# A change to a kernel

A Trainium2 kernel in raw Bass. Each change is traced through the code before it is run; then its result is given, and at the end why.

## The inputs

From the reference program:

~~~python
kernel_name = 'mk_conv_attn_hybrid_d4_conv_nchw256_r4_8990c9'
~~~

The reference program's inputs, by name, type and shape:

~~~text
x: float32 [32, 64, 16, 16]
L0_conv_dw0_w: float32 [64, 1, 3, 3]
L0_conv_dw0_s: float32 [64]
L0_conv_dw0_b: float32 [64]
L0_conv_f0_w1: float32 [128, 64, 1, 1]
L0_conv_f0_s1: float32 [128]
L0_conv_f0_b1: float32 [128]
L0_conv_f0_w2: float32 [64, 128, 1, 1]
L0_conv_f0_s2: float32 [64]
L0_conv_f0_b2: float32 [64]
L0_conv_wq: float32 [64, 64]
L0_conv_wkv: float32 [128, 64]
L0_conv_pos: float32 [1, 49, 64]
L0_conv_scale_p: float32 [1, 1, 64]
L0_conv_dwc_w: float32 [16, 1, 5, 5]
L0_conv_dwc_b: float32 [16]
L0_conv_proj_w: float32 [64, 64]
L0_conv_proj_b: float32 [64]
L0_conv_dw1_w: float32 [64, 1, 3, 3]
L0_conv_dw1_s: float32 [64]
L0_conv_dw1_b: float32 [64]
L0_conv_f1_w1: float32 [128, 64, 1, 1]
L0_conv_f1_s1: float32 [128]
L0_conv_f1_b1: float32 [128]
L0_conv_f1_w2: float32 [64, 128, 1, 1]
L0_conv_f1_s2: float32 [64]
L0_conv_f1_b2: float32 [64]
L1_conv_fc1_w: float32 [16, 64]
L1_conv_ln_g: float32 [16]
L1_conv_ln_b: float32 [16]
L1_conv_fc2_w: float32 [64, 16]
L1_conv_x_weight: float32 [1]
L2_attn_W_x: float32 [128, 64]
L2_attn_b_x: float32 [128]
L2_attn_W_slice: float32 [16, 16]
L2_attn_b_slice: float32 [16]
L2_attn_W_temp: float32 [1, 16]
L2_attn_b_temp: float32 [1]
L2_attn_W_out: float32 [64, 128]
L2_attn_b_out: float32 [64]
L2_ffn_U_i: float32 [64, 64]
L2_ffn_V_i: float32 [64, 64]
L2_ffn_b_i: float32 [64]
L2_ffn_U_f: float32 [64, 64]
L2_ffn_V_f: float32 [64, 64]
L2_ffn_b_f: float32 [64]
L2_ffn_U_c: float32 [64, 64]
L2_ffn_V_c: float32 [64, 64]
L2_ffn_b_c: float32 [64]
L2_ffn_U_o: float32 [64, 64]
L2_ffn_V_o: float32 [64, 64]
L2_ffn_b_o: float32 [64]
L3_attn_q_weight: float32 [64, 64]
L3_ffn_gate_w: float32 [64, 16]
L3_ffn_gate_b: float32 [16]
L3_ffn_w1: float32 [16, 64, 128]
L3_ffn_w2: float32 [16, 64, 128]
L3_ffn_w3: float32 [16, 128, 64]
~~~

## The kernel

This version passes the check below. Parts that the changes do not touch are left out, as marked.

~~~python
from contextlib import ExitStack
import numpy as np
import concourse.bass as bass
from concourse import mybir
ALU = mybir.AluOpType
ACT = mybir.ActivationFunctionType
AXX = mybir.AxisListType.X
F32 = mybir.dt.float32
F16 = mybir.dt.float16
BF16 = mybir.dt.bfloat16
P = 128
C = 64
B = 32
HB = B // 2
# ... lines 15 to 17 left out
TW = 512
# ... lines 19 to 30 left out
LAYOUT = {
    "conv0": dict(ident=128, dw0_w=9, dw0_s=1, dw0_b=1, f0_w1=256, f0_s1=1, f0_b1=1, f0_w2=256, f0_s2=1,
                  f0_b2=1),
    "attn": dict(wq=128, wk=128, wv=128, scale=128, pos=128, toep=16 * 128, dwc_b=1, proj=128, proj_b=1,
                 headmask=128, headind=8, slots=2),
    "rest": dict(dw1_w=9, dw1_s=1, dw1_b=1, f1_w1=256, f1_s1=1, f1_b1=1, f1_w2=256, f1_s2=1, f1_b2=1,
                 center=128, mean=128, pair=128, fold=128, group16=128, fc1=32, ln_g=32, ln_b=32, fc2=128,
                 x_weight=1, eps5=1, lstm_half=1, w_x=256, b_x=1, b_x_row=256, w_slice=128, b_slice=1, w_temp=128, b_temp=1,
# ... lines 39 to 62 left out
def conv_ffn_stage(nc, m, layer, out, stats=None):
# ... lines 64 to 67 left out
    with ExitStack() as c:
# ... lines 69 to 139 left out
        def _(act):
# ... lines 141 to 147 left out
            with act.Fori(0, TILES // 2) as i:
                for k in range(2):
# ... lines 150 to 152 left out
                    act.activation(y[:, k, :], m.bank[k][:], ACT.Identity, bias=dw_b[:, 0:1]).then_inc(y_ready, 1)
                for k in range(2):
                    t = 2 * i + k
                    for h in range(2):
                        act.wait_ge(up_done, 2 * t + h + 1)
                        act.activation(hid[:, k, h, :], m.bank[2 + 2 * k + h][:], ACT.Relu, bias=b1[:, 0:1],
                                       scale=s1[:, 0:1]).then_inc(hid_ready, 1)
                for k in range(2):
                    t = 2 * i + k
                    act.wait_ge(down_done, t + 1)
                    act.activation(branch[:, k, :], m.bank[6 + k][:], ACT.Identity, bias=b2[:, 0:1],
                                   scale=s2[:, 0:1]).then_inc(branch_ready, 1)
        @block.vector
        def _(dve):
# ... lines 167 to 175 left out
            for q in range(9):
                dve.tensor_scalar(diag[:, q, :], p["ident"], taps[:, q:q + 1], None, ALU.mult)\
# ... lines 178 to 195 left out
def attention_stage(nc, m, x2):
# ... lines 197 to 201 left out
    with ExitStack() as c:
# ... lines 203 to 208 left out
        bias = sb("bias", [P, 1])
# ... lines 210 to 222 left out
        names = ("ready0 act_ready0 zeroed ind xw_ready qkv_done base_ready sqa_ready cube_ready s2_ready "
                 "sqb_ready s6_ready root_ready inv_ready factor_ready kq_ready v_ready kv_done kvm_ready "
# ... lines 225 to 228 left out
        bank = m.bank
# ... lines 230 to 233 left out
        def _(pool):
            pool.sem_inc(s["out_ready"], 1)
            pool.memset(xw[:], 0.0).then_inc(s["zeroed"], 1)
            pool.memset(valz[:], 0.0).then_inc(s["zeroed"], 1)
            pool.wait_ge(s["zeroed"], 2)
# ... lines 239 to 257 left out
        def _(pe):
# ... lines 259 to 275 left out
            def kv_and_turn(i, n):
# ... lines 277 to 282 left out
                pe.transpose(bank[5][:, 0:P], kq[:, g % 2, 1, u * P:(u + 1) * P], p["ident"])\
# ... lines 284 to 294 left out
            pe.wait_ge(s["inv_ready"], 4)
# ... lines 296 to 299 left out
            with pe.Fori(0, TILES // 2) as i:
# ... lines 301 to 324 left out
                for j, (u0, nu) in enumerate(chunks):
                    for u in range(nu):
                        mm = pe.transpose(bank[yt_bank[j]][:, u * P:(u + 1) * P], ysum[:, u0 + u, :], p["ident"])
# ... lines 328 to 336 left out
        def _(act):
# ... lines 338 to 341 left out
            act.activation(sc[:, 0, :], p["scale"], ACT.Abs).then_inc(s["act_ready0"], 1)
            act.wait_ge(s["act_ready0"], 1)
            act.activation(sc[:, 1, :], sc[:, 0, :], ACT.Exp, scale=-1.0).then_inc(s["act_ready0"], 1)
            act.wait_ge(s["act_ready0"], 2)
            act.activation(sc[:, 2, :], sc[:, 1, :], ACT.Ln, bias=1.0).then_inc(s["act_ready0"], 1)
            act.activation(sc[:, 3, :], p["scale"], ACT.Relu).then_inc(s["act_ready0"], 1)
            act.wait_ge(s["ready0"], 1)
            act.activation(bias[:], bank[7][:, 0:1], ACT.Identity, bias=p["proj_b"][:, 0:1])\
               .then_inc(s["act_ready0"], 1)
            act.activation(sc[:, 0, 0:1], sc[:, 3, 0:1], ACT.Sqrt).then_inc(s["act_ready0"], 1)
# ... lines 352 to 372 left out
            def root(i, g):
                act.wait_ge(s["s2_ready"], 6 * i + g + 1)
                act.wait_ge(s["s6_ready"], 6 * i + g + 1)
                act.activation(roots[:], norms[:], ACT.Sqrt).then_inc(s["root_ready"], 1)
            act.wait_ge(s["ind"], U)
            with act.Fori(0, TILES // 2) as i:
# ... lines 379 to 398 left out
                for j, (u0, nu) in enumerate(chunks):
                    act.wait_ge(s["proj_done"], 5 * i + j + 1)
                    act.activation(proj[:, u0 * P:(u0 + nu) * P], bank[proj_bank[j]][:, 0:nu * P], ACT.Identity,
                                   bias=bias[:, 0:1]).then_inc(s["proj_ready"], 1)
        @block.vector
        def _(dve):
# ... lines 405 to 409 left out
            dve.tensor_tensor(inv_sc[:], sc[:, 2, :], sc[:, 3, :], ALU.add).then_inc(s["inv_ready"], 1)
            dve.wait_ge(s["inv_ready"], 1)
            dve.reciprocal(inv_sc[:], inv_sc[:]).then_inc(s["inv_ready"], 1)
            dve.wait_ge(s["inv_ready"], 2)
            dve.tensor_tensor(wq[:], p["wq"], inv_sc[:], ALU.mult)
            dve.tensor_tensor(wk[:], p["wk"], inv_sc[:], ALU.mult)
            dve.tensor_tensor(pos[:], p["pos"], inv_sc[:], ALU.mult).then_inc(s["inv_ready"], 1)
            dve.tensor_scalar(floor[:], inv_sc[:], 1e-6, None, ALU.mult).then_inc(s["inv_ready"], 1)
            dve.wait_ge(s["inv_ready"], 4)
# ... lines 419 to 422 left out
            def base_of(i, g):
# ... lines 424 to 427 left out
                dve.tensor_tensor(b[:, 0], kps, over3(pos[:]), ALU.add).then_inc(s["inv_ready"], 1)
                dve.scalar_tensor_tensor(b[:, 1], qps, 0.0, over3(floor[:]), ALU.max, ALU.add)
                dve.wait_ge(s["inv_ready"], 6 * i + g + 5)
# ... lines 431 to 440 left out
            def normalise(i, g):
                dve.wait_ge(s["root_ready"], 6 * i + g + 1)
                dve.reciprocal(factor[:, 0, :], roots[:, 1, :]).then_inc(s["factor_ready"], 1)
# ... lines 444 to 464 left out
            def divide(i, g):
# ... lines 466 to 469 left out
                dve.reciprocal(den[:, 1], den[:, 0]).then_inc(s["den_ready"], 1)
# ... lines 471 to 501 left out
def whiten_stage(nc, m):
    p = m.par
    with ExitStack() as c:
# ... lines 505 to 525 left out
        ga, bias = sb("ga", [P, HB]), sb("bias", [P, HB])
        mat = sb("mat", [P, 4, P])
        names = ("dve_step act_step st_ready pair_done var_ready std_ready sums_ready fold_done mu_ready xm_done "
                 "xv_ready fc1_done hvar_ready hstd_ready hrelu_ready turn_done ht_ready fc2_done sig_ready "
                 "centre_ready xc_ready xt_done xt_ready gram_done tile_gram mask_ready folded trace_in trace_done "
# ... lines 531 to 534 left out
        bank = m.bank
        @block.tensor
        def _(pe):
            pe.sem_inc(s["app_done"], 1)
            pe.sem_inc(s["tile_gram"], 1)
            pe.sem_inc(s["xt_done"], 1)
# ... lines 541 to 548 left out
            pe.transpose(bank[2][0:2 * HD, 0:HB], h[:, 7, :], p["ident"][0:HB, 0:HB]).then_inc(s["turn_done"], 1)
# ... lines 550 to 553 left out
            with pe.Fori(0, TILES // 2) as i:
                for k in range(2):
# ... lines 556 to 558 left out
                    for q in range(4):
                        mm = pe.transpose(bank[5 + k][:, q * P:(q + 1) * P], xc[:, k, q * P:(q + 1) * P], p["ident"])
                    mm.then_inc(s["xt_done"], 1)
# ... lines 562 to 592 left out
        def _(act):
            act.sem_inc(s["xc_ready"], 4)
            act.wait_ge(s["var_ready"], 1)
            act.activation(a[:], gvar[:], ACT.Sqrt).then_inc(s["std_ready"], 1)
            act.wait_ge(s["xm_done"], 1)
            act.activation(scal[:, 0:1], bank[3][:, 0:1], ACT.Sqrt).then_inc(s["scale_ready"], 1)
            act.wait_ge(s["hvar_ready"], 1)
            act.activation(hs[:, 2, :], hs[:, 1, :], ACT.Sqrt).then_inc(s["hstd_ready"], 1)
# ... lines 601 to 604 left out
            with act.Fori(0, TILES // 2) as i:
                for k in range(2):
                    t = 2 * i + k
                    act.wait_ge(s["xt_done"], 2 * i + 1)
                    for q in range(2):
                        n = 2 * t + q
                        act.activation(xc[:, k, q * HW:(q + 1) * HW], m.xa[:, bass.ds(n * HW, HW)], ACT.Identity,
                                       scale=a[:, bass.ds(n, 1)], bias=bc[:, bass.ds(n, 1)])\
                           .then_inc(s["xc_ready"], 1)
        @block.vector
        def _(dve):
# ... lines 616 to 637 left out
            dve.wait_ge(s["std_ready"], 1)
            link(dve.reciprocal(a[:], a[:]))
# ... lines 640 to 663 left out
            link(dve.reciprocal(hs[:, 3, :], hs[:, 2, :]))
# ... lines 665 to 670 left out
            with dve.Fori(0, TILES // 2) as i:
                for k in range(2):
                    t = 2 * i + k
                    dve.wait_ge(s["xt_done"], t + 2)
# ... lines 675 to 677 left out
            link(dve.reciprocal(scal[:, 3:4], scal[:, 0:1]))
# ... lines 679 to 692 left out
            link(dve.scalar_tensor_tensor(sigma[:], p["ident"], 1.0 / (B * HW), sigma[:], ALU.mult, ALU.add))
            link(dve.tensor_tensor(pw[:, 3, :], sigma[:], p["ident"], ALU.mult))
            dve.tensor_reduce(sums[:, 2:3], pw[:, 3, :], AXX, ALU.add).then_inc(s["trace_in"], 1)
            dve.wait_ge(s["trace_done"], 1)
            link(dve.reciprocal(scal[:, 6:7], bank[1][:, 0:1]))
            link(dve.tensor_scalar(sigma[:], sigma[:], scal[:, 6:7], None, ALU.mult))
            link(dve.tensor_scalar(pw[:, 3, :], sigma[:], 1.5, None, ALU.mult))
            dve.scalar_tensor_tensor(pw[:, 0, :], p["ident"], -0.5, pw[:, 3, :], ALU.mult, ALU.add)\
# ... lines 701 to 711 left out
            link(dve.tensor_tensor(bias[:], gate[:], b[:], ALU.mult))
            dve.wait_ge(s["wb_done"], 1)
            link(dve.tensor_tensor(bias[:], bias[:], bank[0][:, 0:HB], ALU.add))
            dve.sem_inc(s["b_ready"], 1)
            def matrix(n, k):
                dve.tensor_scalar(mat[:, k, :], wP[:], a[:, bass.ds(n, 1)], None, ALU.mult).then_inc(s["scaled"], 1)
                dve.wait_ge(s["scaled"], n + 1)
                dve.scalar_tensor_tensor(mat[:, k, :], p["ident"], ga[:, bass.ds(n, 1)], mat[:, k, :],
                                         ALU.mult, ALU.add).then_inc(s["mat_ready"], 1)
            dve.wait_ge(s["wp_ready"], 1)
            with dve.Fori(0, HB // 4) as i:
# ... lines 723 to 725 left out
                for k in range(4):
# ... lines 727 to 729 left out
                    dve.scalar_tensor_tensor(x, bank[k + 1][:, 0:HW], bias[:, bass.ds(n, 1)], x, ALU.add, ALU.add)\
                       .then_inc(s["out_ready"], 1)
def slice_attention_stage(nc, m):
    p = m.par
    LOG_NEG_LOG_EPS = float(np.log(-np.log(np.float32(1e-6)), dtype=np.float32))
    with ExitStack() as c:
        def sb(name, shape, dt=F32):
            return c.enter_context(nc.sbuf_tensor(f"sl_{name}", shape, dt))
        b_slice = sb("b_slice", [P, 1])
        sq, std, xn = sb("sq", [P, 2, TW]), sb("std", [P, 2, TW]), sb("xn", [P, 2, TW])
        xps = sb("xps", [P, 2, TW])
        clip, logit = sb("clip", [P, 2, TW]), sb("logit", [P, 2, TW])
        negmax = sb("negmax", [P, 2, 2])
        ex = sb("ex", [P, 2, 2, TW])
        tot, f = sb("tot", [P, 2, 4]), sb("f", [P, 4, 4])
# ... lines 745 to 752 stand in the diff
        block = c.enter_context(nc.Block())
        bank = m.bank
        XP, LG, TM = (4, 7), (2, 0), (3, 1)
        @block.tensor
        def _(pe):
            pe.sem_inc(s["xpt_done"], 1)
            pe.sem_inc(s["gt_done"], 1)
            pe.sem_inc(s["o_done"], 1)
            pe.sem_inc(s["lt_done"], 1)
            with pe.Fori(0, TILES // 2) as i:
                pe.wait_ge(s["out_ready"], 2 * i + 1)
                pe.wait_ge(s["logit_ready"], 4 * i + 1)
                for k in range(2):
                    pe.matmul(bank[k][:], p["center"], tile_of(m.xa, 2 * i + k), start=True, stop=True)\
                      .then_inc(s["centred"], 1)
                for k in range(2):
                    pe.wait_ge(s["sq_ready"], 2 * i + k + 1)
                    pe.matmul(bank[2 + k][:], p["mean"], sq[:, k, :], start=True, stop=True)\
                      .then_inc(s["var_done"], 1)
                for k in range(2):
                    t = 2 * i + k
                    pe.wait_ge(s["xn_ready"], 2 * i + 2)
                    for h in range(2):
                        pe.wait_ge(s["xps_ready"], 2 * t + 1)
                        pe.wait_ge(s["gtm_ready"], 2 * i + 1)
                        pe.wait_ge(s["bm_ready"], 2 * i + 1)
                        pe.matmul(bank[XP[h]][:], p["w_x"][:, h * P:(h + 1) * P], xn[:, k, :],
                                  start=True, stop=True).then_inc(s["xp_done"], 1)
                    pe.wait_ge(s["xpt_ready"], 2 * t + 1)
                    pe.wait_ge(s["et_ready"], 4 * i + 1)
                    for q in range(4):
                        mm = pe.matmul(bank[5 + q // 2][:, (q % 2) * 2 * P:(q % 2 + 1) * 2 * P],
                                       xn[:, k, q * P:(q + 1) * P], p["w_x"], start=True, stop=True)
                        if q % 2:
                            mm.then_inc(s["xpt_done"], 1)
                    for h in range(2):
                        pe.wait_ge(s["xps_ready"], 2 * t + h + 2)
                        pe.wait_ge(s["logit_ready"], 2 * t + 1)
                        pe.matmul(bank[TM[h]][:], p["w_temp"], xps[:, h, :], start=True, stop=True)
                        pe.matmul(bank[LG[h]][:], p["w_slice"], xps[:, h, :], start=True, stop=True)\
                          .then_inc(s["lt_done"], 1)
                for k in range(2):
                    t = 2 * i + k
                    pe.wait_ge(s["xpt_ready"], 4 * i + 5)
                    pe.wait_ge(s["et_ready"], 2 * t + 1)
                    for h in range(2):
                        pe.wait_ge(s["ex_ready"], 4 * t + 2 * h + 3)
                        for q in range(4):
                            mm = pe.transpose(bank[5 + h][:, q * P:(q + 1) * P], ex[:, k, h, q * P:(q + 1) * P],
                                              p["ident"])
                        mm.then_inc(s["et_done"], 1)
# ... lines 804 to 813 left out
                    pe.wait_ge(s["bm_ready"], t + 1)
                    for n in range(4):
                        mm = pe.matmul(bank[7][:, n * P:(n + 1) * P], gtm[:, n, :],
                                       p["w_out"][:, (n // 2) * P:(n // 2 + 1) * P], start=True, stop=True)
                    mm.then_inc(s["b_done"], 1)
                    pe.wait_ge(s["bm_ready"], t + 2)
                    pe.wait_ge(s["out_ready"], t + 1)
                    pe.wait_ge(s["logit_ready"], 4 * i + 5)
                    for b in range(2):
                        for h in range(2):
                            mm = pe.matmul(bank[2][:, b * HW:(b + 1) * HW], bm[:, 2 * h + b, :],
                                           ex[:, k, h, b * HW:(b + 1) * HW], start=(h == 0), stop=(h == 1))
                    mm.then_inc(s["o_done"], 1)
        @block.scalar
        def _(act):
# ... lines 829 to 835 stand in the diff
                    act.wait_ge(s["centred"], 2 * i + k + 1)
# ... lines 837 to 844 stand in the diff
                        act.wait_ge(s["xp_done"], 2 * t + h + 1)
# ... lines 846 to 851 stand in the diff
                        for b in range(2):
                            act.activation(ex[:, k, h, b * HW:(b + 1) * HW], logit[:, h, b * HW:(b + 1) * HW],
                                           ACT.Exp, bias=negmax[:, h, b:b + 1],
                                           accum_out=tot[:, k, 2 * h + b:2 * h + b + 1]).then_inc(s["ex_ready"], 1)
                for k in range(2):
                    t = 2 * i + k
                    for h in range(2):
                        act.wait_ge(s["et_done"], 2 * t + h + 1)
                        act.wait_ge(s["gt_done"], t + 1)
                        act.activation(et[:, h, :], bank[5 + h][:], ACT.Copy).then_inc(s["et_ready"], 1)
        @block.vector
        def _(dve):
            dve.sem_inc(s["xpt_ready"], 1)
            dve.sem_inc(s["bm_ready"], 1)
            dve.sem_inc(s["gtm_ready"], 1)
            dve.sem_inc(s["logit_ready"], 1)
            dve.sem_inc(s["out_ready"], 1)
            dve.tensor_scalar(b_slice[:], p["b_slice"], LOG_NEG_LOG_EPS, None, ALU.subtract).then_inc(s["bs_ready"], 1)
            dve.wait_ge(s["bs_ready"], 1)
            with dve.Fori(0, TILES // 2) as i:
# ... lines 872 to 879 stand in the diff
                    t = 2 * i + k
                    for j in range(2):
                        dve.wait_ge(s["xpt_done"], 2 * t + j + 2)
                        if k == 0:
                            dve.wait_ge(s["gt_done"], 2 * i + 1)
                        dve.tensor_tensor(xpt[:, k, 2 * j:2 * j + 2, :],
                                          bank[5 + j][:].rearrange("p (q n) -> p q n", q=2),
                                          p["b_x_row"].unsqueeze(1).broadcast_to([P, 2, 2 * P]), ALU.add)\
                           .then_inc(s["xpt_ready"], 1)
                    for h in range(2):
                        n = 2 * t + h
                        dve.wait_ge(s["lt_done"], n + 2)
                        dve.tensor_scalar(clip[:, h, :], bank[TM[h]][:], p["b_temp"][:, 0:1], 0.4, ALU.add, ALU.min)\
                           .then_inc(s["clip1"], 1)
# ... lines 894 to 902 stand in the diff
                        dve.wait_ge(s["logit_ready"], n + 2)
                        dve.tensor_reduce(negmax[:, h, :], logit[:, h, :].rearrange("p (b n) -> p b n", b=2),
                                          AXX, ALU.max).then_inc(s["max_ready"], 1)
                        dve.wait_ge(s["max_ready"], n + 1)
                        dve.tensor_scalar(negmax[:, h, :], negmax[:, h, :], -1.0, None, ALU.mult)\
                           .then_inc(s["negmax_ready"], 1)
                for k in range(2):
                    t = 2 * i + k
                    dve.wait_ge(s["ex_ready"], 4 * t + 5)
                    dve.reciprocal(f[:, 0, :], tot[:, k, :]).then_inc(s["f_step"], 1)
                    dve.wait_ge(s["f_step"], 5 * t + 1)
                    dve.tensor_tensor(f[:, 1, :], tot[:, k, :], f[:, 0, :], ALU.mult).then_inc(s["f_step"], 1)
                    dve.wait_ge(s["f_step"], 5 * t + 2)
                    dve.tensor_scalar(f[:, 1, :], f[:, 1, :], 1e-5, None, ALU.add).then_inc(s["f_step"], 1)
                    dve.wait_ge(s["f_step"], 5 * t + 3)
                    dve.reciprocal(f[:, 2, :], f[:, 1, :]).then_inc(s["f_step"], 1)
# ... lines 919 to 935 left out
def lstm_stage(nc, m):
    p = m.par
    STEPS = 8
    CH = STEPS * HB
    SC = 2.0 ** 12
    with ExitStack() as c:
        def sb(name, shape, dt=F32):
            return c.enter_context(nc.sbuf_tensor(f"ls_{name}", shape, dt))
        xn = sb("xn", [P, COLS + CH])
        hs = sb("hs", [P, COLS])
        sq, std = sb("sq", [P, 4, TW]), sb("std", [P, 4, TW])
        u = sb("u", [P, 3, P])
        bias = sb("bias", [P, P])
        vs, rest = sb("vs", [P, 3, P]), sb("rest", [P, 3, P])
        vp = [sb(f"v{k}", [P, 3, P], BF16) for k in range(3)]
        gates, ig, cell, hc, tc = (sb("gates", [P, 3, HB]), sb("ig", [P, HB]), sb("cell", [P, HB]),
# ... lines 952 to 958 stand in the diff
        s = {n: sem(n) for n in names}
        block = c.enter_context(nc.Block())
        bank = m.bank
        xn_bt = xn[:, 0:COLS].rearrange("p (t b) -> p b t", b=HB)
        hs_bt = hs[:].rearrange("p (t b) -> p b t", b=HB)
        xa_bt = m.xa[:].rearrange("p (b t) -> p b t", b=HB)
        @block.tensor
        def _(pe):
            pe.sem_inc(s["var_done"], 1)
            with pe.Fori(0, TILES // 4) as i:
                for k in range(4):
                    pe.wait_ge(s["xn_ready"], 4 * i + 1)
                    pe.matmul(bank[k][:], p["center"], tile_of(m.xa, 4 * i + k), start=True, stop=True)\
                      .then_inc(s["centred"], 1)
                for k in range(4):
                    pe.wait_ge(s["sq_ready"], 4 * i + k + 1)
                    pe.matmul(bank[4 + k][:], p["mean"], sq[:, k, :], start=True, stop=True)\
                      .then_inc(s["var_done"], 1)
            def prepare(chunk, b, part):
                if part == 0:
                    pe.matmul(bank[b][:, 0:3 * CH], bias[0:3, :], p["gate_sel"][0:3, :], start=True, stop=False,
# ... lines 980 to 984 left out
            pe.wait_ge(s["xn_ready"], TILES + 1)
            pe.wait_ge(s["u_ready"], 1)
            pe.wait_ge(s["zeros"], 1)
            for part in range(4):
                prepare(0, 0, part)
            with pe.Fori(0, HW // (2 * STEPS)) as i:
                for b in range(2):
                    for q in range(STEPS):
                        t = 2 * STEPS * i + STEPS * b + q
                        pe.wait_ge(s["h1_ready"], t + 1)
                        for part in range(3):
                            for g in range(3):
                                o = bank[b][:, (3 * q + g) * HB:(3 * q + g + 1) * HB]
                                pe.matmul(o, vp[part][:, g, :], h1[:], start=False, stop=False,
                                          skip_group_check=True)
                        pe.wait_ge(s["h2_ready"], t + 1)
                        for part in range(2):
                            for g in range(3):
                                o = bank[b][:, (3 * q + g) * HB:(3 * q + g + 1) * HB]
                                mm = pe.matmul(o, vp[part][:, g, :], h2[:], start=False, stop=(part == 1),
                                               skip_group_check=True)
                        mm.then_inc(s["z_done"], 1)
                        if q < 4:
# ... lines 1008 to 1014 stand in the diff
                    act.wait_ge(s["centred"], 4 * i + k + 1)
                    act.wait_ge(s["var_done"], 4 * i + 1)
                    act.activation(sq[:, k, :], bank[k][:], ACT.Square).then_inc(s["sq_ready"], 1)
# ... lines 1018 to 1025 stand in the diff
                for b in range(2):
                    for q in range(STEPS):
                        t = 2 * STEPS * i + STEPS * b + q
                        act.wait_ge(s["z_done"], t + 1)
                        act.activation(gates[:], bank[b][:, 3 * q * HB:3 * (q + 1) * HB].rearrange(
                            "p (g b) -> p g b", g=3), ACT.Tanh).then_inc(s["gates_ready"], 1)
                        act.wait_ge(s["cell_ready"], t + 1)
                        act.activation(tc[:], cell[:], ACT.Tanh).then_inc(s["tc_ready"], 1)
        @block.vector
        def _(dve):
            dve.sem_inc(s["xn_ready"], 1)
            count = [0]
            def link(ins):
                count[0] += 1
                ins.then_inc(s["w_step"], 1)
                dve.wait_ge(s["w_step"], count[0])
# ... lines 1042 to 1045 left out
            link(dve.tensor_scalar(bias[0:3, :], p["lstm_b"][0:3, :], p["lstm_half"][0:3, :], None, ALU.mult))
            link(dve.tensor_copy(vp[0][:], vs[:]))
            link(dve.tensor_tensor(rest[:], vs[:], vp[0][:], ALU.subtract))
            link(dve.tensor_copy(vp[1][:], rest[:]))
            link(dve.tensor_tensor(vs[:], rest[:], vp[1][:], ALU.subtract))
            dve.tensor_copy(vp[2][:], vs[:])
            dve.memset(xn[:, COLS:COLS + CH], 0.0)
            dve.memset(hc[:], 0.0)
            dve.memset(h1[:], 0.0)
            link(dve.memset(h2[:], 0.0))
            dve.sem_inc(s["u_ready"], 1)
            dve.sem_inc(s["zeros"], 1)
            dve.sem_inc(s["h1_ready"], 1)
            dve.sem_inc(s["h2_ready"], 1)
            dve.sem_inc(s["hc_ready"], 1)
            with dve.Fori(0, TILES // 4) as i:
# ... lines 1062 to 1069 stand in the diff
            with dve.Fori(0, HW // (2 * STEPS)) as i:
                for b in range(2):
                    for q in range(STEPS):
                        t = 2 * STEPS * i + STEPS * b + q
                        dve.wait_ge(s["gates_ready"], t + 1)
                        dve.scalar_tensor_tensor(ig[:], gates[:, 0, :], 1.0, gates[:, 1, :], ALU.add, ALU.mult)\
                           .then_inc(s["ig_ready"], 1)
                        dve.wait_ge(s["ig_ready"], t + 1)
                        dve.wait_ge(s["hc_ready"], t + 1)
                        dve.scalar_tensor_tensor(cell[:], ig[:], 0.5, hc[:], ALU.mult, ALU.add)\
                           .then_inc(s["cell_ready"], 1)
                        dve.tensor_scalar(og[:], gates[:, 2, :], SC / 2, SC / 2, ALU.mult, ALU.add)\
                           .then_inc(s["og_ready"], 1)
                        dve.wait_ge(s["og_ready"], t + 1)
                        dve.wait_ge(s["tc_ready"], t + 1)
# ... lines 1085 to 1087 left out
                        dve.wait_ge(s["h32_ready"], t + 1)
                        dve.tensor_tensor(h2[:], h32, h1[:], ALU.subtract).then_inc(s["h2_ready"], 1)
                        dve.scalar_tensor_tensor(hc[:], h32, 1.0 / SC, cell[:], ALU.mult, ALU.mult)\
                           .then_inc(s["hc_ready"], 1)
                    t0 = 2 * STEPS * i + STEPS * b
                    x = xa_bt[:, :, bass.ds(t0, STEPS)]
                    dve.scalar_tensor_tensor(x, hs_bt[:, :, bass.ds(t0, STEPS)], 1.0 / SC, x, ALU.mult, ALU.add)\
                       .then_inc(s["out_ready"], 1)
def sigmoid_attention_stage(nc, m):
    p = m.par
    with ExitStack() as c:
        def sb(name, shape, dt=F32):
            return c.enter_context(nc.sbuf_tensor(f"sg_{name}", shape, dt))
        sem = c.enter_context(StageSemaphores(nc, "sg"))
        sq, std, xn = sb("sq", [P, 2, TW]), sb("std", [P, 2, TW]), sb("xn", [P, 2, TW])
# ... lines 1103 to 1109 stand in the diff
        bank = m.bank
        SB = (6, 7, 3)
        @block.tensor
        def _(pe):
            pe.sem_inc(s["v_done"], 1)
            pe.sem_inc(s["s_done"], 1)
            with pe.Fori(0, TILES // 2) as i:
                pe.wait_ge(s["out_ready"], 2 * i + 1)
                pe.wait_ge(s["att_ready"], 8 * i + 1)
                for k in range(2):
                    pe.matmul(bank[k][:], p["center"], tile_of(m.xa, 2 * i + k), start=True, stop=True)\
                      .then_inc(s["centred"], 1)
                for k in range(2):
                    pe.wait_ge(s["sq_ready"], 2 * i + k + 1)
                    pe.matmul(bank[2 + k][:], p["mean"], sq[:, k, :], start=True, stop=True)\
                      .then_inc(s["var_done"], 1)
                for k in range(2):
                    t = 2 * i + k
                    pe.wait_ge(s["xn_ready"], 2 * i + 2)
                    pe.wait_ge(s["q_ready"], 2 * t + 1)
                    pe.matmul(bank[4][:], p["q_w"], xn[:, k, :], start=True, stop=True).then_inc(s["q_done"], 1)
                    pe.wait_ge(s["xt_ready"], t + 1)
                    for q in range(4):
                        mm = pe.transpose(bank[5][:, q * P:(q + 1) * P], xn[:, k, q * P:(q + 1) * P], p["ident"])
                    mm.then_inc(s["xt_done"], 1)
                    pe.wait_ge(s["q_ready"], 2 * t + 3)
# ... lines 1136 to 1146 left out
                        h, b = n // 2, n % 2
                        pe.wait_ge(s["att_ready"], 4 * t + n + 2)
                        for q in range(2):
                            mm = pe.matmul(bank[k][C * h:C * (h + 1), b * HW:(b + 1) * HW],
                                           xt[:, (2 * b + q) * P + C * h:(2 * b + q) * P + C * (h + 1)],
                                           att[:, n % 3, q * HW:(q + 1) * HW], start=(q == 0), stop=(q == 1))
                        mm.then_inc(s["v_done"], 1)
                    scores(0)
                    scores(1)
                    for n in range(4):
                        values(n)
                        if n < 2:
                            scores(n + 2)
        @block.scalar
# ... lines 1161 to 1167 stand in the diff
                for k in range(2):
                    act.wait_ge(s["centred"], 2 * i + k + 1)
# ... lines 1170 to 1177 stand in the diff
                    act.wait_ge(s["s_done"], 4 * t + 1)
                    for h in range(2):
                        r = slice(C * h, C * (h + 1))
                        act.activation(qz[r, h, :], bank[4][r, :], ACT.Copy).then_inc(s["q_ready"], 1)
                    for n in range(4):
                        act.wait_ge(s["s_done"], 4 * t + n + 2)
                        act.wait_ge(s["v_done"], 4 * t + (0 if n < 3 else n - 2) + 1)
                        act.activation(att[:, n % 3, :], bank[SB[n % 3]][:], ACT.Sigmoid).then_inc(s["att_ready"], 1)
        @block.vector
        def _(dve):
            dve.sem_inc(s["xt_ready"], 1)
            dve.sem_inc(s["out_ready"], 1)
            dve.memset(qz[:], 0.0).then_inc(s["zeroed"], 1)
            with dve.Fori(0, TILES // 2) as i:
# ... lines 1192 to 1199 stand in the diff
                    dve.wait_ge(s["xt_done"], t + 1)
                    dve.wait_ge(s["v_done"], 4 * t + 1)
                    dve.tensor_copy(xt[:], bank[5][:]).then_inc(s["xt_ready"], 1)
                    dve.wait_ge(s["v_done"], 4 * t + 5)
                    x = tile_of(m.xa, t)
                    dve.tensor_tensor(x, bank[k][:], x, ALU.add).then_inc(s["out_ready"], 1)
def route_stage(nc, m):
    p = m.par
    G = TILES * 4 * 2
    with ExitStack() as c:
        def sb(name, shape, dt=F32):
            return c.enter_context(nc.sbuf_tensor(f"ro_{name}", shape, dt))
        sem = c.enter_context(StageSemaphores(nc, "ro"))
        sq, std, xn = sb("sq", [P, 2, TW]), sb("std", [P, 2, TW]), sb("xn", [P, 2, TW])
        x1 = sb("x1", [P, 2, TW], F16)
        lg = sb("lg", [P, G, E])
        e, e2, pick = sb("e", [P, G, E]), sb("e2", [P, G, E]), sb("pick", [P, G, E])
        masks = sb("masks", [P, 2, G, E])
# ... lines 1218 to 1224 stand in the diff
        bank = m.bank
        @block.tensor
        def _(pe):
            pe.sem_inc(s["gate_done"], 1)
            with pe.Fori(0, TILES // 2) as i:
                for k in range(2):
                    pe.wait_ge(s["xn_ready"], 2 * i + 1)
                    pe.matmul(bank[k][:], p["center"], tile_of(m.xa, 2 * i + k), start=True, stop=True)\
                      .then_inc(s["centred"], 1)
                for k in range(2):
                    pe.wait_ge(s["sq_ready"], 2 * i + k + 1)
                    pe.matmul(bank[2 + k][:], p["mean"], sq[:, k, :], start=True, stop=True)\
                      .then_inc(s["var_done"], 1)
                for k in range(2):
                    pe.wait_ge(s["xn_ready"], 2 * i + k + 2)
                    pe.wait_ge(s["lg_ready"], 2 * i + 1)
                    for q in range(4):
                        mm = pe.matmul(bank[4 + k][:, q * 2 * E:(q + 1) * 2 * E], xn[:, k, q * P:(q + 1) * P],
                                       p["gate_w"], start=True, stop=True)
                    mm.then_inc(s["gate_done"], 1)
            pe.wait_ge(s["d_ready"], 1)
            for t in range(TILES):
                if t >= 2:
                    pe.wait_ge(s["dt_ready"], t - 1)
                for q in range(4):
                    g = 2 * (4 * t + q)
                    mm = pe.transpose(bank[6 + t % 2][0:2 * E, q * P:(q + 1) * P],
                                      e2[:, g:g + 2, :].rearrange("p g e -> p (g e)"), p["ident"])
# ... lines 1253 to 1259 stand in the diff
                    act.wait_ge(s["centred"], 2 * i + k + 1)
# ... lines 1261 to 1268 stand in the diff
                act.wait_ge(s["dt_done"], t + 1)
                if t >= 2:
                    act.wait_ge(s["stored"], 16 * (t - 1))
                act.activation(dt[:, t % 2, :], bank[6 + t % 2][0:2 * E, :], ACT.Copy).then_inc(s["dt_ready"], 1)
        @block.sync
        def _(sp):
            for t in range(TILES):
                sp.wait_ge(s["dt_ready"], t + 1)
                if t:
                    sp.wait_ge(s["stored"], 16 * t)
                sp.dma_start(m.route[:, :, t, :].rearrange("h e n -> (h e) n"), dt[:, t % 2, :])\
                  .then_inc(s["stored"], 16)
            sp.wait_ge(s["stored"], 16 * TILES)
        @block.gpsimd
        def _(pool):
            pool.wait_ge(m.moe_landed, 32)
            n = 0
            def link(ins):
                nonlocal n
                n += 1
                ins.then_inc(s["w_step"], 1)
                pool.wait_ge(s["w_step"], n)
            link(pool.tensor_scalar(wb[:, 0, :], m.w12[:], 1.0 / XSCALE, None, ALU.mult))
            link(pool.tensor_copy(m.wp[0][:], wb[:, 0, :]))
            link(pool.tensor_tensor(wb[:, 1, :], wb[:, 0, :], m.wp[0][:], ALU.subtract))
            link(pool.tensor_copy(m.wp[1][:], wb[:, 1, :]))
            link(pool.tensor_tensor(wb[:, 0, :], wb[:, 1, :], m.wp[1][:], ALU.subtract))
            pool.tensor_copy(m.wp[2][:], wb[:, 0, :]).then_inc(s["w_step"], 1)
        @block.vector
        def _(dve):
            dve.sem_inc(s["lg_ready"], 1)
            dve.sem_inc(s["xn_ready"], 1)
            with dve.Fori(0, TILES // 2) as i:
# ... lines 1302 to 1309 stand in the diff
                    t = 2 * i + k
                    dve.wait_ge(s["xn_ready"], t + 2)
                    dve.tensor_scalar(x1[:, k, :], xn[:, k, :], XSCALE, None, ALU.mult).then_inc(s["x1_ready"], 1)
                    dve.wait_ge(s["x1_ready"], t + 1)
                    for h in range(2):
                        r = slice(C * h, C * (h + 1))
                        o = m.xs[h][:, bass.ds(t * TW, TW)]
                        dve.tensor_copy(o[0:C, :], x1[r, k, :])
                        dve.scalar_tensor_tensor(o[C:P, :], xn[r, k, :], XSCALE, x1[r, k, :],
                                                 ALU.mult, ALU.subtract).then_inc(s["parts_ready"], 1)
                for k in range(2):
                    t = 2 * i + k
                    dve.wait_ge(s["gate_done"], t + 2)
                    dve.tensor_tensor(lg[:, bass.ds(t * 8, 8), :].rearrange("p (q h) e -> p q (h e)", h=2),
                                      bank[4 + k][:, 0:8 * E].rearrange("p (q n) -> p q n", q=4),
                                      p["gate_b"].unsqueeze(1).broadcast_to([P, 4, 2 * E]), ALU.add)\
# ... lines 1326 to 1350 left out
            link(dve.reciprocal(top[:, 0, :], top[:, 3, :]))
            dve.tensor_tensor(e2[:], e2[:], over(top[:, 0, :]), ALU.mult).then_inc(s["d_ready"], 1)
def expert_stage(nc, m):
    p = m.par
    with ExitStack() as c:
# ... lines 1356 to 1361 left out
        s = {n: sem(n) for n in ("warm", "up1_done", "up2_done", "gated_ready", "hid_ready", "down_done",
# ... lines 1363 to 1366 left out
        bank = m.bank
# ... lines 1368 to 1418 left out
        def _(act):
            act.sem_inc(s["gated_ready"], 2)
            act.activation(gated[:, 0, 0:1], p["ident"][:, 0:1], ACT.Silu).then_inc(s["warm"], 1)
            act.wait_ge(s["warm"], 1)
# ... lines 1423 to 1470 left out
def build(nc, x, dram, out):
    m = Mem()
    m.x, m.dram, m.out = x, dram, out
    with ExitStack() as c:
# ... lines 1475 to 1479 left out
        m.bank = [c.enter_context(nc.psum_tensor(f"bank{k}", [P, TW], F32)) for k in range(8)]
# ... lines 1481 to 1485 left out
        m.eps5 = m.par["eps5"]
# ... lines 1487 to 1499 left out
def both(w, cols=None):
    o = np.zeros((2 * w.shape[0], 2 * w.shape[1]), w.dtype)
# ... lines 1502 to 1508 left out
def by_half(w):
    o = np.zeros((P, 2 * w.shape[1]), w.dtype)
# ... lines 1511 to 1513 left out
def out_by_half(w):
    o = np.zeros((w.shape[0], 2 * P), w.dtype)
# ... lines 1516 to 1518 left out
def padded_rows(a, n=P):
    o = np.zeros((n, a.shape[1]), a.dtype)
    o[:a.shape[0]] = a
    return o
def lay_out(v):
# ... lines 1524 to 1538 left out
    q["scale"] = rows(np.tile(v["L0_conv_scale_p"].reshape(C), 2))
    pos = np.zeros((P, P), f)
# ... lines 1541 to 1544 left out
    toep = np.zeros((P, HD, P), f)
# ... lines 1546 to 1559 left out
    q["ident"] = np.eye(P, dtype=f)
# ... lines 1561 to 1584 left out
    lstm_b = np.zeros((3, P), f)
# ... lines 1586 to 1591 left out
    q["eps5"] = np.full((P, 1), 1e-5, f)
# ... lines 1593 to 1606 left out
def heads8(w):
    o = np.zeros((P, P), w.dtype)
# ... lines 1609 to 1624 left out
~~~

## The check

Each version is built for the chip and then run in the instruction-level simulator with its race detector on. The run must end, and the outputs must be finite and agree with the reference within bounds. A version can fail by a data race, a semaphore race, a deadlock, NaN or inf, wrong values, a read of memory that it has not written, or a refusal by the build. The simulator fills memory that was never written with NaN and refuses most reads of bytes that still belong to an earlier tile.

## Change 1, to the kernel above

~~~diff
--- before.py
+++ after.py
@@ -745,8 +745,8 @@
         xpt = sb("xpt", [P, 2, 4, 2 * P])
         et = sb("et", [P, 2, TW])
         gtm, bm = sb("gtm", [P, 4, P]), sb("bm", [P, 4, P])
-        names = ("bs_ready centred sq_ready var_done std_ready inv_ready xn_ready xp_done xps_ready lt_done "
-                 "clip1 clip2 clip3 logit_ready max_ready negmax_ready ex_ready xpt_done xpt_ready et_done "
+        names = ("bs_ready centred sq_ready var_done std_ready ln_ready xn_ready xp_done xps_ready lt_done "
+                 "clip1 clip2 ln_temp inv_temp logit_ready max_ready negmax_ready ex_ready xpt_done xpt_ready et_done "
                  "et_ready gt_done gtm_ready b_done f_step bm_ready o_done out_ready warm").split()
         sem = c.enter_context(StageSemaphores(nc, "sl"))
         s = {n: sem(n) for n in names}
@@ -829,7 +829,7 @@
             act.sem_inc(s["ex_ready"], 1)
             act.sem_inc(s["et_ready"], 1)
             act.sem_inc(s["xps_ready"], 1)
-            act.activation(std[:, 0, 0:1], p["ident"][:, 0:1], ACT.Sqrt).then_inc(s["warm"], 1)
+            act.activation(std[:, 0, 0:1], p["ident"][:, 0:1], ACT.Exp).then_inc(s["warm"], 1)
             act.wait_ge(s["warm"], 1)
             with act.Fori(0, TILES // 2) as i:
                 for k in range(2):
@@ -837,8 +837,11 @@
                     act.activation(sq[:, k, :], bank[k][:], ACT.Square).then_inc(s["sq_ready"], 1)
                 for k in range(2):
                     act.wait_ge(s["var_done"], 2 * i + k + 1)
-                    act.activation(std[:, k, :], bank[2 + k][:], ACT.Sqrt, bias=m.eps5[:, 0:1])\
-                       .then_inc(s["std_ready"], 1)
+                    act.activation(std[:, k, :], bank[2 + k][:], ACT.Ln, bias=m.eps5[:, 0:1])\
+                       .then_inc(s["ln_ready"], 1)
+                for k in range(2):
+                    act.wait_ge(s["ln_ready"], 2 * i + k + 1)
+                    act.activation(std[:, k, :], std[:, k, :], ACT.Exp, scale=-0.5).then_inc(s["std_ready"], 1)
                 for k in range(2):
                     t = 2 * i + k
                     for h in range(2):
@@ -846,6 +849,12 @@
                         act.wait_ge(s["lt_done"], 2 * t + 1)
                         act.activation(xps[:, h, :], bank[XP[h]][:], ACT.Identity, bias=p["b_x"][:, 0:1])\
                            .then_inc(s["xps_ready"], 1)
+                    for h in range(2):
+                        n = 2 * t + h
+                        act.wait_ge(s["clip2"], n + 1)
+                        act.activation(clip[:, h, :], clip[:, h, :], ACT.Ln).then_inc(s["ln_temp"], 1)
+                        act.wait_ge(s["ln_temp"], n + 1)
+                        act.activation(clip[:, h, :], clip[:, h, :], ACT.Exp, scale=-1.0).then_inc(s["inv_temp"], 1)
                     for h in range(2):
                         act.wait_ge(s["negmax_ready"], 2 * t + h + 1)
                         act.wait_ge(s["o_done"], 2 * i + 1)
@@ -872,8 +881,6 @@
                 for k in range(2):
                     t = 2 * i + k
                     dve.wait_ge(s["std_ready"], t + 1)
-                    dve.reciprocal(std[:, k, :], std[:, k, :]).then_inc(s["inv_ready"], 1)
-                    dve.wait_ge(s["inv_ready"], t + 1)
                     dve.wait_ge(s["xpt_done"], 4 * i + 1)
                     dve.tensor_tensor(xn[:, k, :], bank[k][:], std[:, k, :], ALU.mult).then_inc(s["xn_ready"], 1)
                 for k in range(2):
@@ -894,9 +901,9 @@
                         dve.wait_ge(s["clip1"], n + 1)
                         dve.tensor_scalar(clip[:, h, :], clip[:, h, :], -0.4, 0.5, ALU.max, ALU.add)\
                            .then_inc(s["clip2"], 1)
-                        dve.wait_ge(s["clip2"], n + 1)
-                        dve.reciprocal(clip[:, h, :], clip[:, h, :]).then_inc(s["clip3"], 1)
-                        dve.wait_ge(s["clip3"], n + 1)
+                    for h in range(2):
+                        n = 2 * t + h
+                        dve.wait_ge(s["inv_temp"], n + 1)
                         dve.wait_ge(s["ex_ready"], 4 * t + 1)
                         dve.scalar_tensor_tensor(logit[:, h, :], bank[LG[h]][:], b_slice[:, 0:1], clip[:, h, :],
                                                  ALU.add, ALU.mult).then_inc(s["logit_ready"], 1)
@@ -952,7 +959,7 @@
                                    sb("hc", [P, HB]), sb("tc", [P, HB]))
         og = sb("og", [P, HB])
         h1, h2 = sb("h1", [P, HB], F16), sb("h2", [P, HB], F16)
-        names = ("w_step u_ready centred sq_ready var_done std_ready inv_ready xn_ready zeros warm z_done "
+        names = ("w_step u_ready centred sq_ready var_done std_ready ln_ready xn_ready zeros warm z_done "
                  "gates_ready ig_ready cell_ready tc_ready og_ready h1_ready h32_ready h2_ready hc_ready "
                  "out_ready").split()
         sem = c.enter_context(StageSemaphores(nc, "ls"))
@@ -1008,7 +1015,7 @@
                             prepare(2 * i + b + 1, 1 - b, q)
         @block.scalar
         def _(act):
-            act.activation(std[:, 0, 0:1], p["ident"][:, 0:1], ACT.Sqrt).then_inc(s["warm"], 1)
+            act.activation(std[:, 0, 0:1], p["ident"][:, 0:1], ACT.Exp).then_inc(s["warm"], 1)
             act.wait_ge(s["warm"], 1)
             with act.Fori(0, TILES // 4) as i:
                 for k in range(4):
@@ -1018,8 +1025,11 @@
                 for k in range(4):
                     act.wait_ge(s["var_done"], 4 * i + k + 2)
                     act.wait_ge(s["xn_ready"], 4 * i + 1)
-                    act.activation(std[:, k, :], bank[4 + k][:], ACT.Sqrt, bias=m.eps5[:, 0:1])\
-                       .then_inc(s["std_ready"], 1)
+                    act.activation(std[:, k, :], bank[4 + k][:], ACT.Ln, bias=m.eps5[:, 0:1])\
+                       .then_inc(s["ln_ready"], 1)
+                for k in range(4):
+                    act.wait_ge(s["ln_ready"], 4 * i + k + 1)
+                    act.activation(std[:, k, :], std[:, k, :], ACT.Exp, scale=-0.5).then_inc(s["std_ready"], 1)
             act.wait_ge(s["xn_ready"], TILES + 1)
             act.activation(std[:, 0, 0:1], p["ident"][:, 0:1], ACT.Tanh).then_inc(s["warm"], 1)
             with act.Fori(0, HW // (2 * STEPS)) as i:
@@ -1062,8 +1072,6 @@
                 for k in range(4):
                     t = 4 * i + k
                     dve.wait_ge(s["std_ready"], t + 1)
-                    dve.reciprocal(std[:, k, :], std[:, k, :]).then_inc(s["inv_ready"], 1)
-                    dve.wait_ge(s["inv_ready"], t + 1)
                     dve.tensor_tensor(xn_bt[:, bass.ds(2 * t, 2), :], bank[k][:].rearrange("p (b t) -> p b t", b=2),
                                       std[:, k, :].rearrange("p (b t) -> p b t", b=2), ALU.mult)\
                        .then_inc(s["xn_ready"], 1)
@@ -1103,7 +1111,7 @@
         qz = sb("qz", [P, 2, TW])
         xt = sb("xt", [P, TW])
         att = sb("att", [P, 3, TW])
-        names = ("zeroed warm centred sq_ready var_done std_ready inv_ready xn_ready q_done q_ready xt_done "
+        names = ("zeroed warm centred sq_ready var_done std_ready ln_ready xn_ready q_done q_ready xt_done "
                  "xt_ready s_done att_ready v_done out_ready").split()
         s = {n: sem(n) for n in names}
         block = c.enter_context(nc.Block())
@@ -1161,7 +1169,7 @@
         def _(act):
             act.sem_inc(s["q_ready"], 1)
             act.sem_inc(s["att_ready"], 1)
-            act.activation(std[:, 0, 0:1], p["ident"][:, 0:1], ACT.Sqrt).then_inc(s["warm"], 1)
+            act.activation(std[:, 0, 0:1], p["ident"][:, 0:1], ACT.Exp).then_inc(s["warm"], 1)
             act.wait_ge(s["warm"], 1)
             act.wait_ge(s["zeroed"], 1)
             with act.Fori(0, TILES // 2) as i:
@@ -1170,8 +1178,11 @@
                     act.activation(sq[:, k, :], bank[k][:], ACT.Square).then_inc(s["sq_ready"], 1)
                 for k in range(2):
                     act.wait_ge(s["var_done"], 2 * i + k + 1)
-                    act.activation(std[:, k, :], bank[2 + k][:], ACT.Sqrt, bias=m.eps5[:, 0:1])\
-                       .then_inc(s["std_ready"], 1)
+                    act.activation(std[:, k, :], bank[2 + k][:], ACT.Ln, bias=m.eps5[:, 0:1])\
+                       .then_inc(s["ln_ready"], 1)
+                for k in range(2):
+                    act.wait_ge(s["ln_ready"], 2 * i + k + 1)
+                    act.activation(std[:, k, :], std[:, k, :], ACT.Exp, scale=-0.5).then_inc(s["std_ready"], 1)
                 for k in range(2):
                     t = 2 * i + k
                     act.wait_ge(s["q_done"], t + 1)
@@ -1192,8 +1203,6 @@
                 for k in range(2):
                     t = 2 * i + k
                     dve.wait_ge(s["std_ready"], t + 1)
-                    dve.reciprocal(std[:, k, :], std[:, k, :]).then_inc(s["inv_ready"], 1)
-                    dve.wait_ge(s["inv_ready"], t + 1)
                     dve.tensor_tensor(xn[:, k, :], bank[k][:], std[:, k, :], ALU.mult).then_inc(s["xn_ready"], 1)
                 for k in range(2):
                     t = 2 * i + k
@@ -1218,7 +1227,7 @@
         top = sb("top", [P, 4, G])
         wb = sb("wb", [P, 2, 2 * E * HID])
         dt = sb("dt", [2 * E, 2, TW])
-        names = ("warm centred sq_ready var_done std_ready inv_ready xn_ready x1_ready parts_ready gate_done "
+        names = ("warm centred sq_ready var_done std_ready ln_ready xn_ready x1_ready parts_ready gate_done "
                  "lg_ready exp_in e_ready step w_step d_ready dt_done dt_ready stored").split()
         s = {n: sem(n) for n in names}
         block = c.enter_context(nc.Block())
@@ -1253,7 +1262,7 @@
                 mm.then_inc(s["dt_done"], 1)
         @block.scalar
         def _(act):
-            act.activation(std[:, 0, 0:1], p["ident"][:, 0:1], ACT.Sqrt).then_inc(s["warm"], 1)
+            act.activation(std[:, 0, 0:1], p["ident"][:, 0:1], ACT.Exp).then_inc(s["warm"], 1)
             act.wait_ge(s["warm"], 1)
             with act.Fori(0, TILES // 2) as i:
                 for k in range(2):
@@ -1261,8 +1270,11 @@
                     act.activation(sq[:, k, :], bank[k][:], ACT.Square).then_inc(s["sq_ready"], 1)
                 for k in range(2):
                     act.wait_ge(s["var_done"], 2 * i + k + 1)
-                    act.activation(std[:, k, :], bank[2 + k][:], ACT.Sqrt, bias=m.eps5[:, 0:1])\
-                       .then_inc(s["std_ready"], 1)
+                    act.activation(std[:, k, :], bank[2 + k][:], ACT.Ln, bias=m.eps5[:, 0:1])\
+                       .then_inc(s["ln_ready"], 1)
+                for k in range(2):
+                    act.wait_ge(s["ln_ready"], 2 * i + k + 1)
+                    act.activation(std[:, k, :], std[:, k, :], ACT.Exp, scale=-0.5).then_inc(s["std_ready"], 1)
             act.wait_ge(s["exp_in"], 1)
             act.activation(e[:], lg[:], ACT.Exp).then_inc(s["e_ready"], 1)
             for t in range(TILES):
@@ -1302,8 +1314,6 @@
                 for k in range(2):
                     t = 2 * i + k
                     dve.wait_ge(s["std_ready"], t + 1)
-                    dve.reciprocal(std[:, k, :], std[:, k, :]).then_inc(s["inv_ready"], 1)
-                    dve.wait_ge(s["inv_ready"], t + 1)
                     dve.wait_ge(s["gate_done"], 2 * i + 1)
                     dve.tensor_tensor(xn[:, k, :], bank[k][:], std[:, k, :], ALU.mult).then_inc(s["xn_ready"], 1)
                 for k in range(2):
~~~

### Trace

**Step 1. The hunks.**
- Slice names: `inv_ready` becomes `ln_ready`; `clip3` becomes `ln_temp` and `inv_temp`, one semaphore more.
- Slice ACT warm-up: `Sqrt` becomes `Exp` into `std[:, 0, 0:1]`.
- Slice ACT: `Ln` of `bank[2 + k]` into `std[:, k]` (`ln_ready`), then `Exp(scale=-0.5)` in place (`std_ready`).
- Slice ACT: new `Ln` and `Exp(scale=-1.0)` in place on `clip[:, h]`, with `clip2`, `ln_temp`, `inv_temp`.
- Slice DVE: reciprocal of `std` and its `inv_ready` wait removed.
- Slice DVE: reciprocal of `clip` removed with waits on `clip2` and `clip3`; the `h` loop is split; new wait on `inv_temp`.
- LSTM, sigmoid, route: the same renaming, warm-up, `Ln`/`Exp` pair and removal (LSTM: `bank[4 + k]`, four slots).

**Step 2. Operands and values.** ScalarE reads PSUM and SBUF in fp32; `scale=-1.0` and `ACT.Ln` with a bias are ordinary ACTIVATE forms. `exp(-0.5·ln(v + 1e-5))` equals `1/sqrt(v + 1e-5)`; `v` is a mean of squares, so the argument is at least 1e-5. `clip` is `max(min(x, 0.4), -0.4) + 0.5`, in [0.1, 0.9], so `Ln` is finite. The Trainium skill, "ScalarE: Activation LUTs", gives exp a budget of 400 ULP, about 5e-5 relative; the check's bounds are not printed. The warm-up write stays behind `wait_ge(s["warm"], 1)`.

**Step 3. The `std` chain.** `Exp` for t waits `ln_ready >= t + 1`, raised once per `Ln`: values 1, 2 at i=0, then 3, 4. The DVE multiply waits `std_ready >= t + 1`, now raised by `Exp`. Does the next trip's `Ln` overwrite `std[:, k]` under the multiply? Slice: `Ln` waits `var_done >= 2i + k + 1`; that matmul follows `pe.wait_ge(s["xn_ready"], 2 * i + 2)` and `out_ready >= 2i + 1`. At i=1, `out_ready >= 3` needs both outputs of trip 0, which DVE issues after its multiplies. Sigmoid has the same `out_ready` wait. Route: `xn_ready >= 2i + 1` with a preset of 1 covers both earlier multiplies. LSTM: `act.wait_ge(s["xn_ready"], 4 * i + 1)` stands before `Ln`. The `std` overwrite is ordered in all four stages.

**Step 4. Bank reads after `ln_ready`.** PE rewrites `bank[2 + k]` only after ACT's read? Slice: `bank[LG[0]]` = 2 and `bank[TM[0]]` = 3 are written after `xn_ready >= 2i + 2`. The presets printed for slice DVE hold no `xn_ready`, so this means both multiplies, hence both `std_ready`, hence both `Exp`, each behind `ln_ready`. The chain got longer, not weaker. Sigmoid `SB` includes bank 3, written after `xn_ready >= 2i + 2`, also unpreset in the printed lines: both `Ln` are covered.

**Step 5. What the removed `inv_ready` wait also ordered.** That wait made DVE see a completed DVE instruction, ordering the multiply after all earlier DVE work. The multiply writes `xn[:, k]`. In route, DVE itself reads `xn[:, k]` in the previous trip: `dve.tensor_scalar(x1[:, k, :], xn[:, k, :], ...)` and `dve.scalar_tensor_tensor(o[C:P, :], xn[r, k, :], XSCALE, x1[r, k, :], ...).then_inc(s["parts_ready"], 1)`. No printed line waits on `parts_ready`. Is the write at i=1, k=0 ordered after those reads of trip 0?

**Step 6. Route by hand.** Trip 0 DVE order: mult0, mult1, x1(0), parts(0) twice, x1(1), parts(1) twice, lg(0), lg(1). Trip 1, k=0 waits `std_ready >= 3` and `gate_done >= 3`. `std_ready` 3 descends from `centred` 3, behind `xn_ready >= 3`, which is mult1 of trip 0: earlier than the parts reads. `gate_done >= 3` is the gate matmuls of trip 0, which waited `xn_ready >= 3` and `lg_ready >= 1` (the preset): again no later than mult1.
- `xn[:, 0]`: `dve.wait_ge(s["x1_ready"], 2)` observes x1(1), issued after parts(0). The Trainium skill, "PSUM — Partial Sum Buffer", states the VectorE queue is strict FIFO, so parts(0) is covered.
- `xn[:, 1]`: mult at t=3 writes it; parts(1) reads it. Between them come lg(0), lg(1), mult(t=2). The waits at t=3 are `std_ready >= 4`, `gate_done >= 3`. `var_done` 4 follows `sq_ready` 4 and, in PE order, the gate matmuls of trip 0; none waits for `lg_ready >= 2` or `parts_ready`. `lg_ready >= 3` is waited by PE only before trip 1's gate matmuls, after the variance matmul that raises `var_done` 4. No semaphore edge leads from parts(1) to the write.
Before the change, `wait_ge(s["inv_ready"], t + 1)` observed a reciprocal issued after parts(1), which supplied that edge.

**Step 7. Weight of that finding.** It is a write after read on one engine, with three instructions between. Bass-level practice in this kernel: `x1[:, k]` is rewritten at t=2 after `xn_ready >= 4`, which observes a later DVE instruction; in the LSTM loop `og` is rewritten after `ig_ready`, likewise later. The kernel's DVE rewrites carry such edges throughout, and this one has lost its edge. The Trainium skill, "VectorE: DVE Perf Modes", measures a stale same-engine read after write and says one intervening instruction removes it; on write after read it does not say. By semaphores the pair is unordered on every schedule, from trip 1 to the last. Lines between `lg` and the loop end are left out (1326 onward).

**Step 8. Other stages' `xn`.** Slice and sigmoid: the printed readers of `xn` are PE only; slice keeps `xpt_done >= 4i + 1`, and `std_ready` descends from `out_ready >= 2i + 1`, covering the earlier trip. LSTM writes disjoint columns per t.

**Step 9. `clip`.** `Ln` waits `clip2 >= n + 1`; `Exp` waits `ln_temp >= n + 1`; the logit waits `inv_temp >= n + 1`. The next clip1 write (n+2) waits `lt_done >= n + 4`, whose matmul follows `logit_ready >= 2t + 1` for the new t: at t=1, 3, meaning both logits of t=0, each behind `inv_temp`. Ordered. `negmax[:, h]` rewrite: `ex_ready >= 4t + 1` still precedes it. `TM` banks: `logit_ready` follows both clip1 reads.

**Step 10. Deadlock.** t=0: ACT xps(0), xps(1) → PE `lt_done` 2, 3 → DVE clip2 1, 2 → ACT `inv_temp` 1, 2 → DVE logit, negmax → ACT ex. DVE's earlier `xpt_done` waits are met before the `lt` matmuls. t=1: `ex_ready >= 5` is met by t=0's four exps; `xps` waits `lt_done >= 3`, already reached. The last trip has the same offsets. Each new semaphore has one incrementer. `StageSemaphores` is left out.

**Step 11. Forecast.** Slice, LSTM and sigmoid close on printed waits. The one open pair is in route: the multiply into `xn[:, 1]` at t=3 against the previous trip's `scalar_tensor_tensor` read of `xn[r, 1, :]`, whose only edge went with `inv_ready`. A detector counting same-engine write after read is expected to report it; a pass stays possible if queue order is accepted, and precision ranks behind. The expected result is a data race.

Verdict before the run: it fails with a data race (chance of passing: 38 in 100).

### Result

The version failed with a data race.

~~~text
RaceCondition: Single-core race (core 0)
WRITE(ro_xn) without proper synchronization with prior op READ(ro_xn) which is DVE instruction #2717, but this WRITE is only synchronized with DVE instructions through #2715.
Prior Instruction I-4750 : DVE TensorScalarPtr out=[dt.float16@xs0_set:R[DVE_tmp_4748][[4096, 64], [1, 512]]] in=[dt.float32@ro_xn_set+512:[[1024, 64], [1, 512]], 1024, dt.float16@ro_x1_set+512:[[1024, 64], [1, 512]]] op0=AluOpType.mult reverse0=False op1=AluOpType.subtract reverse1=False apply_transpose=False is_tensor_scalar_addr=False is_scalar_tensor_tensor=True is_tensor_tensor_scan=False negate_second_output=False  update:S[ro_parts_ready]++1
Current Instruction I-4708 : DVE TensorTensor wait:S[ro_gate_done]>=R[DVE_tmp_4699] out=[dt.float32@ro_xn_set+512:[[1024, 128], [1, 512]]] in=[dt.float32@bank1_set:[[512, 128], [1, 512]], dt.float32@ro_std_set+512:[[1024, 128], [1, 512]]] op=AluOpType.mult  update:S[ro_xn_ready]++1
~~~

## Trying a fix

Step 6 found this: #2717, the `scalar_tensor_tensor` for k=1, h=0, reads `xn` at offset 512; the t=3 multiply rewrites it, synchronized only through #2715. The deleted `inv_ready` wait ordered it. A repair needs a DVE wait counting `parts_ready`, also covering h=1.

~~~diff
--- before.py
+++ after.py
@@ -1331,4 +1331,5 @@
                     t = 2 * i + k
                     dve.wait_ge(s["gate_done"], t + 2)
+                    dve.wait_ge(s["parts_ready"], 2 * t + 2)
                     dve.tensor_tensor(lg[:, bass.ds(t * 8, 8), :].rearrange("p (q h) e -> p q (h e)", h=2),
                                       bank[4 + k][:, 0:8 * E].rearrange("p (q n) -> p q n", q=4),
~~~

`parts_ready` rises twice per t, so the wait at k=1 needs 4i + 4: all four reads of the trip are finished before the next trip's multiplies. Every counted increment is issued earlier on the same queue, so no cycle arises, and no preset or zero count is needed. The remaining risk is precision: `Exp` of `Ln` feeds the route choice, and the left-out lines may hide a second fault. A pass is likelier than not. Chance of passing: 82 in 100.

The patched version passed the check.

The pass confirms that counting `parts_ready` closes the race; not run on a chip. It restores a semaphore edge from those reads to the t=3 write and undoes no line of the change. `lg` now waits for reads of `xn`, which it does not touch; the wait at k=0 is not needed. "A repair needs a DVE wait counting `parts_ready`" is too narrow: `xn_ready >= t + 1` before the multiply would also order the t=3 write. No other printed place needs mending.

## Why change 1 failed

The deciding rule comes from the message: for this check, a write after a read of the same bytes on VectorE needs a wait or an explicit drain between them, even on one engine. A wait that observes any compute instruction of that queue issued after the read gives that order. Before the change, the `inv_ready` wait observed a reciprocal issued after those reads.

On a chip: not run. The Trainium skill, "PSUM — Partial Sum Buffer", calls the VectorE queue strict FIFO, and "VectorE: DVE Perf Modes" measures only read after write; five DVE instructions stand between this pair, so likely only the checker objects.

The trace in hindsight. The forecast was right. Step 6 decided it: "No semaphore edge leads from parts(1) to the write", with `inv_ready` named as the lost edge. Step 7's "three instructions between" holds from the last read, h=1; from the reported h=0 read they are copy and read of h=1, lg(0), lg(1), mult(t=2), five in all. The result settles step 11's doubt: the detector counts same-engine write after read and does not accept queue order alone. `xn[:, 0]` was not reported, as step 6 held. The patched version's pass settles the precision doubt of step 2 for this check. Step 2 turns one order round: the warm-up write stands before `wait_ge(s["warm"], 1)`, and the wait holds back what follows it. Step 3 misplaces one wait: in the slice stage `pe.wait_ge(s["xn_ready"], 2 * i + 2)` stands after the variance matmul of its own trip, so only the previous trip's wait precedes that matmul; `out_ready >= 2i + 1` still carries the order. Steps 7 and 10 rested on left-out lines; step 4 on the printed presets being complete.

To carry over. When a change removes a wait, list every buffer that the engine reads or rewrites after that point and check which remaining wait covers the earlier accesses to it, the same engine's own reads in the previous loop trip included.
